# A change to a kernel

A Trainium2 kernel in raw Bass. Each change is traced through the code before it is run; then its result is given, and at the end why.

## The inputs

From the reference program:

~~~python
kernel_name = 'mk_vit_tower_cls_d1_tok_img1024_r4_720e75'
~~~

The reference program's inputs, by name, type and shape:

~~~text
x: float32 [32, 3, 96, 96]
cls_tok: float32 [1, 1, 256]
L0_tok_W: float32 [256, 768]
L0_tok_b: float32 [256]
L0_tok_pos_embd: float32 [1, 36, 256]
L0_attn_Wq: float32 [256, 256]
L0_attn_Wk: float32 [256, 256]
L0_attn_Wv: float32 [256, 256]
L0_attn_Wo: float32 [256, 256]
L0_attn_Wg1: float32 [256, 16]
L0_attn_Wg2: float32 [16, 256]
L0_attn_ln_w: float32 [256]
L0_attn_ln_b: float32 [256]
L0_ffn_gate_weight: float32 [32, 256]
L0_ffn_gate_bias: float32 [32]
L0_ffn_w_gate: float32 [32, 256, 128]
L0_ffn_w_up: float32 [32, 256, 128]
L0_ffn_w_down: float32 [32, 128, 256]
L0_ffn_shared_w_gate: float32 [256, 128]
L0_ffn_shared_w_up: float32 [256, 128]
L0_ffn_shared_w_down: float32 [128, 256]
L0_ffn_anchor_w_gate: float32 [16, 256, 64]
L0_ffn_anchor_w_up: float32 [16, 256, 64]
L0_ffn_anchor_w_down: float32 [16, 64, 256]
~~~

## The kernel

This version passes the check below. Parts that the changes do not touch are left out, as marked.

~~~python
from contextlib import ExitStack
import numpy as np
import concourse.bass as bass
from concourse import mybir
F32 = mybir.dt.float32
I32 = mybir.dt.int32
U32 = mybir.dt.uint32
ALU = mybir.AluOpType
ACT = mybir.ActivationFunctionType
AX = mybir.AxisListType
P = 128
D = 256
KC = D // P
IMAGES, PATCHES = 32, 36
SEQ = PATCHES + 1
TOKENS = IMAGES * SEQ
PC = 3 * 16 * 16 // P
HEADS, HD = 16, 16
TT = 3 * SEQ
TP = 112
TILES = [TT] * (IMAGES // 3) + [IMAGES % 3 * SEQ]
NT = len(TILES)
BLOCKS = [[0, 1], [2, 3], [4, 5], [6, 7], [8, 9], [10]]
NB = len(BLOCKS)
BT = 2 * TT
SIZES = [sum(TILES[t] for t in tiles) for tiles in BLOCKS]
FIRST = [tiles[0] * TT for tiles in BLOCKS]
# ... lines 28 to 30 left out
EXPERTS, GROUPS, TOPK = 32, 4, 6
GE = EXPERTS // GROUPS
ANCHORS = 16
LISTS = EXPERTS + ANCHORS
# ... lines 35 to 39 left out
UP_COLS, ANCHOR_UP_COLS = KC * 2 * HIDDEN, KC * 2 * ANCHOR_HIDDEN
WX, ANCHOR_WX = UP_COLS + D, ANCHOR_UP_COLS + D
ANCHOR_COLS = ANCHORS * ANCHOR_WX
W_COLS = EXPERTS * WX + ANCHOR_COLS
LIST_ROWS = TOKENS
DUMMY_ROW = P + LISTS * LIST_ROWS
ALPHA_COL = D + EXPERTS
TO_ROW = EXPERTS + 1
ROW = ALPHA_COL + 1 + TO_ROW
# ... lines 49 to 88 stand in the diff
          ident_c, cmask_c, turn_c, parity_c, cs_c, before_c, small_c, out):
    with ExitStack() as ctx:
        def sb(name, shape, dt=F32):
            return ctx.enter_context(nc.sbuf_tensor(name, shape, dt))
        def sem(name):
            return ctx.enter_context(nc.semaphore(name))
        W = sb("W", [P, W_COLS])
# ... lines 96 to 134 left out
        spent = sb("spent", [P, spent_words])
# ... lines 136 to 151 left out
        causal = dense(TT)[0:TT]
        cossin = dense(2, SEQ)
        before = dense(P)
# ... lines 155 to 177 stand in the diff
        mv = sb("mv", [P, 3, 2, 2])
        nwt = sb("nwt", [P, 4, 3, 2])
        nwt_i = nwt[:, :, :, :].bitcast(I32)
        scratch = sb("scratch", [P, 560])
        sig = scratch[:, 0:64].rearrange("p (k e) -> p k e", k=2)
        sc = scratch[:, 64:132].rearrange("p (k e) -> p k e", k=2)
        swept = scratch[:, 132:200].rearrange("p (k e) -> p k e", k=2)
        top8 = scratch[:, 200:264].rearrange("p (g e) -> p g e", e=8)
        gs = scratch[:, 264:288].rearrange("p (q g) -> p q g", q=3)
# ... lines 187 to 193 stand in the diff
        unit = sb("unit", [P, 2], U32)
        group_of = sb("group_of", [P, 2])
        chosen = sb("chosen", [P, 2, LISTS])
        base = sb("base", [P, LISTS])
        warm = sb("warm", [P, 1])
        least = sb("least", [P, 2 * GROUPS])
        fifth = sb("fifth", [P, 2])
        magic = sb("magic", [P, 3, 2])
# ... lines 202 to 209 stand in the diff
            v = e_sb[:, at[0]:at[0] + n]
            at[0] += n
            assert at[0] <= 2 * HEADS * TT
            return v
        G = later(GB * ROW).rearrange("p (u r) -> p u r", u=GB)
        GT = later(2 * D).rearrange("p (u k s) -> p u k s", u=2, k=KC)
# ... lines 216 to 231 stand in the diff
        emb_ps, h_emb, ln_ok, xn_ok, xnT_ps, xnT_ok = (sem("emb_ps"), sem("h_emb"), sem("ln_ok"), sem("xn_ok"),
                                                        sem("xnT_ps"), sem("xnT_ok"))
        qk_ps, qk_ok, v_ps, v_ok, wg_ps, wg_ok = (sem("qk_ps"), sem("qk_ok"), sem("v_ps"), sem("v_ok"), sem("wg_ps"),
                                                  sem("wg_ok"))
        gate_ps, gate_ok, rot_ps, rope_ok, qh_ok = sem("gate_ps"), sem("gate_ok"), sem("rot_ps"), sem("rope_ok"), sem("qh_ok")
        en_ps, en_ok, av_ps, og_ok, sq_ok = sem("en_ps"), sem("en_ok"), sem("av_ps"), sem("og_ok"), sem("sq_ok")
        wo_ps, h2_ok, x2_ok, x2T_ps, x2T_ok = (sem("wo_ps"), sem("h2_ok"), sem("x2_ok"), sem("x2T_ps"), sem("x2T_ok"))
        rt_ps, rt_ok, ch_ok, ch_done, rank_ps, slot_ok = (sem("rt_ps"), sem("rt_ok"), sem("ch_ok"), sem("ch_done"),
                                                          sem("rank_ps"), sem("slot_ok"))
        su_ps, ss_ok, sh_ok, sd_ps, hs_ok = sem("su_ps"), sem("ss_ok"), sem("sh_ok"), sem("sd_ps"), sem("hs_ok")
        wide_ok, fold_ps, bias_ok, fold_ok = sem("wide_ok"), sem("fold_ps"), sem("bias_ok"), sem("fold_ok")
        dchain = sem("dchain")
        ini, ini_d = sem("ini"), sem("ini_d")
# ... lines 245 to 256 stand in the diff
        def entry(engine, q, i, top):
            return nc.values_load(table[0:1, q, bass.ds(i, 1)], engines=(engine,), min_val=0, max_val=top,
                                  skip_runtime_bounds_check_because="the table is computed within these bounds")
        def patch_view(b):
            lo = PC * FIRST[b]
# ... lines 262 to 275 left out
        def _(sp):
# ... lines 277 to 284 left out
            def load_patches(b):
                lo = PC * FIRST[b]
                sp.dma_start(patches[:, lo:lo + PC * SIZES[b]], pt[:, lo:lo + PC * SIZES[b]]).then_inc(ld[f"patch{b}"], 16)
            load_patches(1)
            sp.dma_start(w_qkv[:, :, :], wqkv).then_inc(ld["consts"], 16)
            for dst, src in ((turn, turn_c), (parity, parity_c)):
                sp.dma_start(dst[:, :], src).then_inc(ld["consts"], 16)
            sp.dma_start(cossin[:, :, :], cs_c).then_inc(ld["consts"], 16)
            for dst, src in ((w_o, wo), (ln_wb, lnwb), (w_route, gwt), (w_sgu, sgu)):
                sp.dma_start(dst[:, :, :], src).then_inc(ld["rest"], 16)
            for dst, src in ((causal, cmask_c), (before, before_c), (bias_rt, gbias), (w_sd, sd)):
                sp.dma_start(dst[:, :], src).then_inc(ld["rest"], 16)
# ... lines 297 to 309 stand in the diff
            sp.dma_start(of_choice[TT:TP, :, 0:NT - 1, :].rearrange("p c t d -> p c (t d)"),
                         h[TT:TP, 0:NT - 1, :].rearrange("p t d -> p (t d)").unsqueeze(1)
                         .to_broadcast([TP - TT, CHOICES, (NT - 1) * D])).then_inc(ini_d, 16)
            sp.wait_ge(h_emb, NB)
            sp.dma_start(W[:, late[0]:late[1]], wx[:, late[0]:late[1]]).then_inc(ld["late0"], 16)
            sp.wait_ge(h2_ok, NT)
            for p in range(LATE_PIECES):
                width = -(-(late[2] - late[1]) // LATE_PIECES)
                lo = late[1] + p * width
# ... lines 319 to 325 stand in the diff
                if i == FIRST_ROUTED:
                    sp.wait_ge(scat, 16 * NT * TOPK)
# ... lines 328 to 348 stand in the diff
                sp.wait_ge(fin_ok, q + 1)
                sp.dma_start(out_v[:, lo:hi, :], h[0:TP, lo:hi, :]).then_inc(out_st, 16)
            sp.wait_ge(out_st, 16 * len(PIECES[-1]))
        @block.gpsimd
        def _(pool):
            pool.memset(ones[:, :], 1.0).then_inc(ini, 1)
            pool.memset(padrow[:, :], 0.0).then_inc(ini, 1)
            pool.memset(xrow[:, :, ALPHA_COL:ALPHA_COL + 1], ANCHOR_ALPHA)
            pool.iota(token_row[:, 0, :], pattern=[[1, NT]], base=1 - NT, channel_multiplier=OWN_ROWS)
            pool.iota(token_row[:, 1, :], pattern=[[1, NT]], base=1 + TOPK * NT, channel_multiplier=OWN_ROWS).then_inc(ids_ok, 1)
            pool.wait_ge(ids_ok, 1)
            pool.tensor_copy(to_rows[:, :], token_row[:, 0, :]).then_inc(ini, 1)
# ... lines 361 to 369 stand in the diff
                    pool.indirect_dma_start(rows_d, bass.IndirectOffsetOnAxis(ap=slot[0:n, t, j:j + 1], axis=0),
                                            xrow[0:n, t, :], None).then_inc(done, 16)
            for b, tiles in enumerate(BLOCKS[:-2]):
# ... lines 373 to 377 left out
            pool.wait_ge(slot_ok, NB - 1)
            for t in BLOCKS[-2]:
                scatter(t, [0], scat_anchor)
            scatter(NT - 3, [1], scat)
            pool.wait_ge(slot_ok, NB)
# ... lines 383 to 411 stand in the diff
                t, at = BLOCKS[b][i], i * TT
                if b and lo == 0:
                    pe.wait_ge(ld[f"patch{b}"], 16)
# ... lines 415 to 435 left out
            def normed_transposes(b):
# ... lines 437 to 439 left out
                for t in BLOCKS[b]:
                    i, at = within(b, t)
# ... lines 442 to 445 left out
            def project_heads(b):
                n = SIZES[b]
                pe.wait_ge(xnT_ok, b + 1)
                for half in range(2):
                    for c in range(KC):
                        lo = half * D + c * P
# ... lines 452 to 455 left out
            def project_values(b):
                for t in BLOCKS[b]:
                    i, at = within(b, t)
# ... lines 459 to 547 left out
            def rank(b):
                pe.wait_ge(ch_ok, b + 1)
                tiles, bank = BLOCKS[b], B[1]
                if b + 2 < NB:
                    pe.wait_ge(xnT_ok, b + 3)
                for i, t in enumerate(tiles):
                    n, own = TILES[t], slice(i * LISTS, (i + 1) * LISTS)
# ... lines 555 to 562 left out
            def shared_up(b):
# ... lines 564 to 572 left out
                for m in range(2):
                    for k in range(KC):
                        mm = pe.matmul(bank[:, m * BT:m * BT + n], w_sgu[:, k, m * P:(m + 1) * P], x2T[:, k, r:r + n],
                                       start=k == 0, stop=k == KC - 1)
                mm.then_inc(su_ps, 1)
            def shared_down(b):
                pe.wait_ge(sh_ok, b + 1)
                if b == 2:
                    pe.wait_ge(hs_ok, 2)
                elif b > 3:
                    pe.wait_ge(hs_ok, b - 1)
                for t in BLOCKS[b]:
                    (i, at), n = within(b, t), TILES[t]
                    m = pe.matmul(down_bank(b)[0:n, i * D:(i + 1) * D], s_hid[:, b % 2, at:at + n], w_sd[:, :],
                                  start=True, stop=True)
# ... lines 588 to 600 stand in the diff
                if j == -1:
                    embed(0, 0)
                    embed(0, 1)
# ... lines 604 to 618 left out
                own = 1 if j in (2, 3) else 0
# ... lines 620 to 666 left out
            route(NB - 1)
            shared_up(4)
            rank(NB - 1)
# ... lines 670 to 676 stand in the diff
            shared_down(5)
            for _ in range(8):
                pe.matmul(B[3][:, 0:P], ident[:, :], ident[:, :], start=True, stop=True)
            pe.wait_ge(ld["lists"], 16)
            pe.wait_ge(table_ok, 1)
            pe.wait_ge(valid_ok, 1)
            pe.wait_ge(hs_ok, NB - 2)
            def turn_rows(i):
                pe.wait_ge(g_ld[i % GB], 16 * (i // GB + 1))
                for k in range(KC):
# ... lines 687 to 704 stand in the diff
                    pe.wait_ge(ld["late0"], 16)
                    pe.wait_ge(ld["late1"], 16 * LATE_PIECES)
                pe.wait_ge(H_ok, i + 1)
                hid = H if routed(i) else H_anchor
                pe.matmul(B[6 + i % 2][:, 0:D], hid[:, i % 2, :], weights, start=True, stop=True).then_inc(D_ps, 1)
# ... lines 710 to 721 left out
        def _(act):
# ... lines 723 to 761 left out
            def split_heads(b):
                act.wait_ge(rope_ok, b + 1)
                for odd in range(2):
                    m = act.activation(q_two[:, odd, :, 0:SIZES[b]], qk[:, 0:KC, 0:SIZES[b]], ACT.Copy,
                                       scale=parity[:, odd:odd + 1])
# ... lines 767 to 792 left out
            for j in range(0, NB + 1):
                _, ahead, mid, last = stage(j)
# ... lines 795 to 821 left out
            second_copy(NB - 1)
            scores(NB - 1)
            for b in range(3, NB):
# ... lines 825 to 860 stand in the diff
            def mark(ins):
                count[0] += 1
                ins.then_inc(dchain, 1)
# ... lines 864 to 866 left out
            def step(ins):
                until(mark(ins))
# ... lines 869 to 903 left out
            def choose_eight(b):
# ... lines 905 to 912 left out
                for g in range(GROUPS * k):
                    lo = g % GROUPS * GE
# ... lines 915 to 917 left out
                others, own = g0_t.unsqueeze(2).to_broadcast(pair), g0_t.unsqueeze(3).to_broadcast(pair)
# ... lines 919 to 974 left out
            def choice_rows(b):
                t0, k, n = BLOCKS[b][0], len(BLOCKS[b]), TT
                to = xrow[0:n, t0:t0 + k, ALPHA_COL + 1:ALPHA_COL + TO_ROW]
# ... lines 978 to 995 left out
            def choose_and_attend(b, c):
                choose_eight(b)
                here = sweep(b)
                other = row_sums(c)
# ... lines 1000 to 1069 left out
            def rope(b):
# ... lines 1071 to 1073 left out
                r, _ = of_images(rp[:, :, 0:n], b, 2 * KC)
                step(dve.tensor_tensor(r, q, cossin[:, 0, :].unsqueeze(1).unsqueeze(1).to_broadcast(shape), ALU.mult))
                for half in range(2):
# ... lines 1077 to 1079 left out
                    dst, _ = of_images(qk[:, half * KC:(half + 1) * KC, 0:n], b, KC)
# ... lines 1081 to 1132 left out
            def shared_add(b):
                dve.wait_ge(sd_ps, b + 1)
                t0, k, n = BLOCKS[b][0], len(BLOCKS[b]), TILES[BLOCKS[b][0]]
                rows = h[0:n, t0:t0 + k, :]
# ... lines 1137 to 1156 left out
            for j in range(-1, NB + 1):
                coming, ahead, mid, last = stage(j)
# ... lines 1159 to 1201 left out
            E = EXPERTS
            took = [0]
            def tab(n):
                v = tabs[:, took[0]:took[0] + n]
# ... lines 1206 to 1364 stand in the diff
                    n, out, ups = HIDDEN, H, B[2 + i % 2][:, P:2 * P]
# ... lines 1366 to 1392 stand in the diff
                    m = dve.tensor_tensor(h[0:TP, lo:hi, :], h[0:TP, lo:hi, :], parts[:, c, lo:hi, :], ALU.add)
                    if c == CHOICES - 1:
                        m.then_inc(fin_ok, 1)
                if c < CHOICES - 1:
                    step(m)
def host_layout(a):
# ... lines 1399 to 1408 left out
    def lists(gate, up, down):
        n, _, hidden = gate.shape
# ... lines 1411 to 1426 left out
def constants():
    tok = np.arange(TT)
# ... lines 1429 to 1434 left out
    cs = np.tile(cs, (P // HD, 1, 1))
    row = np.arange(P)
    turn = (row[:, None] == (row[None] ^ (HD // 2))).astype(np.float32)
# ... lines 1438 to 1456 stand in the diff
    import concourse.bacc as bacc
    from concourse.bass_utils import run_bass_kernel_spmd
    nc = bacc.Bacc("TRN2", target_bir_lowering=False, num_devices=1)
# ... lines 1460 to 1467 left out
    rows = r.results[0]["out_h"].reshape(TP, NT, D)[:TT].transpose(1, 0, 2).reshape(NT * TT, D)
    return rows[:TOKENS].reshape(IMAGES, SEQ, D)
~~~

## The check

Each version is built for the chip and then run in the instruction-level simulator with its race detector on. The run must end, and the outputs must be finite and agree with the reference within bounds. A version can fail by a data race, a semaphore race, a deadlock, NaN or inf, wrong values, a read of memory that it has not written, or a refusal by the build. The simulator fills memory that was never written with NaN and refuses most reads of bytes that still belong to an earlier tile.

## Change 1, to the kernel above

~~~diff
--- before.py
+++ after.py
@@ -49,40 +49,34 @@
 SUM_ROWS = NT * TP
 OWN_ROWS = CHOICES * NT
 SPARE_ROW = TP * OWN_ROWS + 8
-ROWS_PACKED = -(-TOKENS * TOPK // P)
-LAST_FILLED = TOKENS * TOPK % P
-FULL = -(-(TOKENS * TOPK - EXPERTS * (P - 1)) // P)
-MIXED = ROWS_PACKED - FULL
-EXTRAS = EXPERTS - 1
-ANCHOR_PACKED = -(-TOKENS // P)
-ANCHOR_TILES = ANCHOR_PACKED + ANCHORS - 1
-KINDS = "A" * ANCHOR_TILES + "FFX" * 12 + "XM" * 6 + "XMM" * 13
+FULL = (TOKENS * TOPK - 1) // P
+ANCHOR_FULL = TOKENS // P
+KINDS = "l" * ANCHORS + "a" * ANCHOR_FULL + "F" * FULL + "L" * EXPERTS
 XT = len(KINDS)
 INDEX = [KINDS[:i].count(k) for i, k in enumerate(KINDS)]
-TILE_AXIS, EXTRA_AXIS = 1000, 2000
-RING = D + 1
+SLOTS = FULL + ANCHOR_FULL
+TABLE = SLOTS + LISTS
+ANCHOR_AXIS = 1000
+YB = 27
+RING = 10
 GB = 6
-PL = 3 * EXPERTS + ANCHORS
 def routed(i):
-    return KINDS[i] != "A"
-def summed(i):
-    return KINDS[i] != "F"
-def sums_before(i):
-    return sum(summed(k) for k in range(i))
-def copied_by_act(i):
-    return KINDS[i] != "F"
-def copies_before(i):
-    return sum(copied_by_act(k) == copied_by_act(i) for k in range(i))
-def number_of(i):
-    return {"A": 0, "F": TILE_AXIS, "M": TILE_AXIS + FULL, "X": EXTRA_AXIS}[KINDS[i]] + INDEX[i]
-FIRST_ROUTED = ANCHOR_TILES
+    return KINDS[i] in "FL"
+def found(i):
+    return KINDS[i] in "Fa"
+def place_of(i):
+    return {"F": 0, "a": FULL, "L": SLOTS, "l": SLOTS + EXPERTS}[KINDS[i]] + INDEX[i]
+def list_weights(i):
+    return ANCHOR_COLS + INDEX[i] * WX if routed(i) else INDEX[i] * ANCHOR_WX
+FIRST_ROUTED = KINDS.index("F")
 EARLY_COLS = 19482
-TRI4 = 3 * LISTS
-SMALL = TRI4 + 23
+OF_SLOT = 3 * LISTS
+BASE0, BASE_SLOT = OF_SLOT + SLOTS, OF_SLOT + SLOTS + LISTS
+TRI4 = BASE_SLOT + LISTS
+SPARE = TRI4 + 16 + 5
+SMALL = SPARE + TABLE
 PIECES = [[(0, 4), (4, 8), (8, NT)]] * (CHOICES - 1) + [[(0, 4), (4, 7), (7, 9), (9, 10), (10, NT)]]
-assert KINDS.count("F") == FULL and KINDS.count("M") == MIXED and KINDS.count("X") == EXTRAS
-assert all(KINDS[:i].count("X") >= min(EXTRAS, INDEX[i] + 1) for i in range(XT) if KINDS[i] == "M")
-assert FULL * D <= ANCHOR_COLS and XT <= P
+assert XT <= P and TABLE == XT and SLOTS <= P
 LATE_PIECES = 10
 BIG = 3.0e38
 def build(nc, pt, wt, posr, brow, wqkv, wo, wg1, wg2, lnwb, gwt, gbias, sgu, sd, wx,
@@ -155,23 +149,22 @@
         until_scattered = cut[0]
         xrow = dense(NT, ROW)
         padrow = dense(ROW)
-        mixed = spent[:, 0:MIXED * RING]
-        mixed_rows = mixed.bitcast(I32)
         ident = sb("ident", [P, P])
         turn = sb("turn", [P, P])
         parity = sb("parity", [P, 2])
         ones = sb("ones", [P, P])
         small = sb("small", [P, SMALL])
-        of_lists = small[:, 0:3 * LISTS].rearrange("p (q l) -> p q l", q=3)
-        iota_a, base0, tri4 = small[:, LISTS:LISTS + ANCHORS], small[:, 2 * LISTS:3 * LISTS], small[:, TRI4:TRI4 + 16]
-        pcol, number, of_number, tile_number, spare_row, last_tile, first_w = (small[:, TRI4 + 16 + q:TRI4 + 17 + q]
-                                                                                  for q in range(7))
-        ring = sb("ring", [P, ANCHOR_PACKED * RING])
+        facts = small[:, 0:3 * LISTS].rearrange("p (q l) -> p q l", q=3)
+        iota_a, of_slot = small[:, 2 * LISTS:2 * LISTS + ANCHORS], small[:, OF_SLOT:OF_SLOT + SLOTS]
+        base0, base_slot = small[:, BASE0:BASE0 + LISTS], small[:, BASE_SLOT:BASE_SLOT + LISTS]
+        tri4 = small[:, TRI4:TRI4 + 16]
+        pcol, number = (small[:, TRI4 + 16 + q:TRI4 + 17 + q] for q in range(2))
+        of_column, less_spare = small[:, TRI4 + 18:SPARE], small[:, SPARE:SMALL]
+        ring = sb("ring", [P, RING * D])
         h = sb("h", [P, NT, D])
-        ring_rows = ring[:, :].bitcast(I32)
         token_row = sb("token_row", [P, 2, NT], I32)
         to_rows = sb("to_rows", [P, NT])
-        spare = sb("spare", [P, 2])
+        spare = sb("spare", [P, TABLE])
         e_sb = sb("e_sb", [P, 2 * HEADS * TT])
         energy = e_sb[:, :].rearrange("p (u h t) -> p u h t", u=2, h=HEADS)
         stats = sb("stats", [P, 2, 6])
@@ -187,7 +180,7 @@
         cmp = scratch[:, 288:352].rearrange("p (q k a b) -> p q k a b", q=2, k=2, a=GROUPS)
         rnk = scratch[:, 352:448].rearrange("p (k l) -> p k l", k=2)
         claimed = scratch[:, 448:544].rearrange("p (k l) -> p k l", k=2)
-        table = scratch[0:1, 0:4 * P].bitcast(I32).rearrange("p (q i) -> p q i", q=4)
+        table = scratch[0:1, 0:3 * TABLE].bitcast(I32).rearrange("p (q i) -> p q i", q=3)
         tv = sb("tv", [P, 2, 8])
         ti = sb("ti", [P, 2, 8], U32)
         ai = sb("ai", [P, 2], U32)
@@ -202,8 +195,8 @@
         top_slots = sb("top_slots", [P, 2, 8])
         slot = sb("slot", [P, NT, 8], I32)
         wsum = sb("wsum", [P, 2, 2])
-        whole = sb("whole", [P, 2 * LISTS], I32)
-        tcol = sb("tcol", [P, 24])
+        whole = sb("whole", [P, LISTS], I32)
+        tcol = sb("tcol", [P, 6])
         valid = turn
         at = [0]
         def later(n):
@@ -216,16 +209,19 @@
         S = later(2 * P).rearrange("p (u s) -> p u s", u=2)
         H = later(2 * P).rearrange("p (u s) -> p u s", u=2)
         tabs = e_sb[:, 0:at[0]]
-        edges = later(2 * P).rearrange("p (u s) -> p u s", u=2)
-        H_anchor = edges
+        H_anchor = later(2 * P).rearrange("p (u s) -> p u s", u=2)
         UPW = sb("UPW", [P, 2, UP_COLS])
-        wcol = sb("wcol", [P, XT])
-        tok_full = sb("tok_full", [P, FULL], I32)
-        Y = W[:, 0:FULL * D].rearrange("p (f d) -> p f d", d=D)
+        wcol = scratch[:, 3 * TABLE:3 * TABLE + XT]
+        tok = scratch[:, 4 * TABLE:4 * TABLE + XT].bitcast(I32)
+        def outcome(i):
+            u = i % YB
+            lo = (u if u < RING else u - RING) * D
+            return (ring if u < RING else spent)[:, lo:lo + D]
+        assert (YB - RING) * D <= until_scattered
         parts = W[0:TP, 0:CHOICES * NT * D].rearrange("p (c t d) -> p c t d", c=CHOICES, t=NT)
         B = [ctx.enter_context(nc.psum_tensor(f"B{i}", [P, 512], F32)) for i in range(8)]
-        rows_d = nc.dram_tensor("rows_d", [DUMMY_ROW + 2 * P, ROW], F32).ap()
-        sums_d = nc.dram_tensor("sums_d", [SPARE_ROW + P, D], F32).ap()
+        rows_d = nc.dram_tensor("rows_d", [DUMMY_ROW + P, ROW], F32).ap()
+        sums_d = nc.dram_tensor("sums_d", [SPARE_ROW + TABLE * P, D], F32).ap()
         ld = {n: sem(f"ld_{n}") for n in ["first", "gates", "consts", "rest", "lists", "late0", "late1"] +
               [f"patch{b}" for b in range(1, NB)]}
         chunk = [sem(f"chunk{c}") for c in range(PC)]
@@ -245,12 +241,11 @@
         scat, scat_anchor, empty = sem("scat"), sem("scat_anchor"), sem("empty")
         cols_ok, table_ps, table_ok = sem("cols_ok"), sem("table_ps"), sem("table_ok")
         g_ld = [sem(f"g_ld{u}") for u in range(GB)]
-        edges_ok, valid_ok, mixed_zero = sem("edges_ok"), sem("valid_ok"), sem("mixed_zero")
-        gt_by = {True: sem("gt_by_act"), False: sem("gt_by_dve")}
+        valid_ok, gt_ok = sem("valid_ok"), sem("gt_ok")
         T_ps, U_ps, silu_ok, H_ok, upw_ok, D_ps, Y_ok = (
             sem("T_ps"), sem("U_ps"), sem("silu_ok"), sem("H_ok"), sem("upw_ok"), sem("D_ps"), sem("Y_ok"))
-        meta_ok, acc_ok, ring_ok, ids_ok, spared = sem("meta_ok"), sem("acc_ok"), sem("ring_ok"), sem("ids_ok"), sem("spared")
-        sent_anchor, sent_full, sent_mixed = sem("sent_anchor"), sem("sent_full"), sem("sent_mixed")
+        meta_ok, ids_ok = sem("meta_ok"), sem("ids_ok")
+        sent = [sem(f"sent{u}") for u in range(YB)]
         fin_ld = [[sem(f"fin_ld{c}_{q}") for q in range(len(PIECES[c]))] for c in range(CHOICES)]
         fin_ok, out_st = sem("fin_ok"), sem("out_st")
         block = ctx.enter_context(nc.Block())
@@ -297,13 +292,10 @@
             for b in range(2, NB):
                 load_patches(b)
             sp.wait_ge(ini, 6)
-            of_list = rows_d[0:LISTS * LIST_ROWS, :].rearrange("(l r) n -> r l n", r=LIST_ROWS)
-            for half in range(2):
-                sp.dma_start(of_list[half * P:(half + 1) * P, :, :],
-                             padrow[:, :].unsqueeze(1).to_broadcast([P, LISTS, ROW])).then_inc(empty, 16)
+            of_list = rows_d[P:P + LISTS * LIST_ROWS, :].rearrange("(l r) n -> r l n", r=LIST_ROWS)
+            sp.dma_start(of_list[0:P, :, :], padrow[:, :].unsqueeze(1).to_broadcast([P, LISTS, ROW])).then_inc(empty, 16)
             sp.dma_start(W[:, 0:late[0]], wx[:, 0:late[0]]).then_inc(ld["lists"], 16)
-            for half in range(2):
-                sp.dma_start(rows_d[DUMMY_ROW + half * P:DUMMY_ROW + (half + 1) * P, :], padrow[:, :]).then_inc(ini_d, 16)
+            sp.dma_start(rows_d[DUMMY_ROW:DUMMY_ROW + P, :], padrow[:, :]).then_inc(ini_d, 16)
             of_choice = sums_d[1:1 + TP * OWN_ROWS, :].rearrange("(p c t) d -> p c t d", c=CHOICES, t=NT)
             n = TILES[-1]
             sp.dma_start(of_choice[n:TP, :, NT - 1, :], padrow[n:TP, 0:D].unsqueeze(1).to_broadcast([TP - n, CHOICES, D])).then_inc(ini_d, 16)
@@ -319,7 +311,7 @@
                 hi = min(lo + width, late[2])
                 sp.dma_start(W[:, lo:hi], wx[:, lo:hi]).then_inc(ld["late1"], 16)
             sp.wait_ge(scat_anchor, 16 * NT)
-            sp.wait_ge(ini_d, 16 * 4)
+            sp.wait_ge(ini_d, 16 * 3)
             sp.wait_ge(table_ok, 1)
             sp.wait_ge(av_ps, NT)
             def load_rows(i):
@@ -328,21 +320,23 @@
                 if i >= GB:
                     sp.wait_ge(T_ps, i - GB + 1)
                     sp.wait_ge(meta_ok, i - GB + 1)
-                row = entry(mybir.EngineType.SP, 1, i, DUMMY_ROW + P)
+                row = entry(mybir.EngineType.SP, 1, place_of(i), DUMMY_ROW)
                 sp.dma_start(G[:, i % GB, :], rows_d[bass.ds(row, P), :]).then_inc(g_ld[i % GB], 16)
             def load_part(c):
                 k = c + 1 if c < TOPK else 0
                 for q, (lo, hi) in enumerate(PIECES[k]):
                     sp.dma_start(parts[:, k, lo:hi, :], of_choice[:, c, lo:hi, :]).then_inc(fin_ld[k][q], 16)
+            def landed(first, last):
+                for i in range(max(first, last + 1 - YB), last + 1):
+                    sp.wait_ge(sent[i % YB], 16 * (i // YB + 1))
             for i in range(XT):
                 load_rows(i)
                 if i == XT - 16:
-                    sp.wait_ge(sent_anchor, 16 * ANCHOR_PACKED)
-                    sp.wait_ge(sent_full, 16 * FULL)
+                    landed(0, FIRST_ROUTED - 1)
                     load_part(TOPK)
-            sp.wait_ge(D_ps, XT)
-            sp.wait_ge(sent_mixed, 16 * MIXED)
             for c in range(TOPK):
+                last = XT - TOPK + c
+                landed(FIRST_ROUTED if c == 0 else last, last)
                 load_part(c)
             out_v = out.rearrange("(p t) n -> p t n", t=NT)
             for q, (lo, hi) in enumerate(PIECES[-1]):
@@ -361,9 +355,8 @@
             pool.tensor_copy(xrow[:, :, ROW - 1], token_row[:, 1, :]).then_inc(ini, 1)
             pool.memset(h[:, :, :], 0.0).then_inc(ini, 1)
             pool.memset(v_pad[:, :, :, :], 0.0).then_inc(ini, 1)
-            pool.memset(ring[:, :], 0.0).then_inc(ring_ok, 1)
             pool.wait_ge(ini, 6)
-            pool.wait_ge(empty, 32)
+            pool.wait_ge(empty, 16)
             def scatter(t, choices, done):
                 n = TILES[t]
                 for j in choices:
@@ -383,29 +376,11 @@
             scatter(NT - 1, [0], scat_anchor)
             for t in range(NT - 3, NT):
                 scatter(t, range(2 if t == NT - 3 else 1, CHOICES), scat)
-            pool.wait_ge(hs_ok, NB)
-            pool.memset(spent[:, 0:until_scattered], 0.0).then_inc(mixed_zero, 1)
-            pool.wait_ge(scat_anchor, 16 * NT)
-            pool.wait_ge(scat, 16 * NT * TOPK)
-            pool.wait_ge(ini_d, 16 * 4)
-            pool.memset(spent[:, until_scattered:MIXED * RING], 0.0).then_inc(mixed_zero, 1)
-            def send(rows, src, done):
-                pool.indirect_dma_start(sums_d, bass.IndirectOffsetOnAxis(ap=rows, axis=0), src, None).then_inc(done, 16)
-            for t in range(ANCHOR_PACKED):
-                pool.wait_ge(acc_ok, min(t + ANCHORS, ANCHOR_TILES))
-                if t == ANCHOR_PACKED - 1:
-                    pool.wait_ge(spared, 1)
-                send(ring_rows[:, t * RING + D:(t + 1) * RING], ring[:, t * RING:t * RING + D], sent_anchor)
-            for i in range(FIRST_ROUTED, XT):
-                k = INDEX[i]
-                if KINDS[i] == "F":
-                    pool.wait_ge(Y_ok, k + 1)
-                    send(tok_full[:, k:k + 1], Y[:, k, :], sent_full)
-                if KINDS[i] == "M":
-                    pool.wait_ge(acc_ok, sums_before(i) + 1)
-                    if k == MIXED - 1:
-                        pool.wait_ge(spared, 2)
-                    send(mixed_rows[:, k * RING + D:(k + 1) * RING], mixed[:, k * RING:k * RING + D], sent_mixed)
+            pool.wait_ge(ini_d, 16 * 3)
+            for i in range(XT):
+                pool.wait_ge(Y_ok, i + 1)
+                pool.indirect_dma_start(sums_d, bass.IndirectOffsetOnAxis(ap=tok[:, i:i + 1], axis=0),
+                                        outcome(i), None).then_inc(sent[i % YB], 16)
         @block.tensor
         def _(pe):
             def embed(b, i, lo=0, hi=PC):
@@ -588,13 +563,9 @@
                 m.then_inc(sd_ps, 1)
             def table_rows():
                 pe.wait_ge(cols_ok, 1)
-                for q, column in enumerate((0, 1, 2, 3)):
-                    m = pe.matmul(B[6][0:1, q * P:(q + 1) * P], tcol[:, column:column + 1], ident[:, :], start=True, stop=True)
+                for q in range(3):
+                    m = pe.matmul(B[6][0:1, q * P:(q + 1) * P], tcol[:, 3 + q:4 + q], ident[:, :], start=True, stop=True)
                 m.then_inc(table_ps, 1)
-            def slot_bounds():
-                pe.wait_ge(edges_ok, 1)
-                pe.matmul(B[1][:, 0:2 * P], ones[:, :], edges[:, :, :].rearrange("p a b -> p (a b)"),
-                          start=True, stop=True).then_inc(table_ps, 1)
             for j in range(-1, NB + 1):
                 coming, ahead, mid, last = stage(j)
                 tiles = BLOCKS[mid] if mid is not None else []
@@ -670,7 +641,6 @@
             stay_busy(12, 3, w_sgu)
             table_rows()
             shared_down(3)
-            slot_bounds()
             shared_up(5)
             shared_down(4)
             stay_busy(4, 3, w_sgu)
@@ -687,18 +657,22 @@
                     m = pe.transpose(B[i % 2][:, k * P:(k + 1) * P], G[:, i % GB, k * P:(k + 1) * P], ident[:, :])
                 m.then_inc(T_ps, 1)
             def up(i):
-                pe.wait_ge(gt_by[copied_by_act(i)], copies_before(i) + 1)
-                pe.wait_ge(upw_ok, i + 1)
+                pe.wait_ge(gt_ok, i + 1)
+                if found(i):
+                    pe.wait_ge(upw_ok, 1 + sum(found(k) for k in range(i)))
                 n = 2 if routed(i) else 1
                 for m in range(n):
                     for k in range(KC):
                         at = (k * n + m) * P
-                        mm = pe.matmul(B[2 + i % 2][:, m * P:(m + 1) * P], UPW[:, i % 2, at:at + P], GT[:, i % 2, k, :],
+                        w = UPW[:, i % 2, at:at + P] if found(i) else W[:, list_weights(i) + at:list_weights(i) + at + P]
+                        mm = pe.matmul(B[2 + i % 2][:, m * P:(m + 1) * P], w, GT[:, i % 2, k, :],
                                        start=k == 0, stop=k == KC - 1)
                 mm.then_inc(U_ps, 1)
             def down_weights(i):
                 size, at = (WX, UP_COLS) if routed(i) else (ANCHOR_WX, ANCHOR_UP_COLS)
-                e = entry(mybir.EngineType.PE, 0, i, (W_COLS if routed(i) else ANCHOR_COLS) - size)
+                if not found(i):
+                    return W[:, list_weights(i) + at:list_weights(i) + at + D]
+                e = entry(mybir.EngineType.PE, 0, place_of(i), (W_COLS if routed(i) else ANCHOR_COLS) - size)
                 return W[:, bass.ds(e, size)][:, at:at + D]
             def down(i, weights):
                 if i == FIRST_ROUTED:
@@ -825,36 +799,32 @@
                 shared_silu(b)
             def copy_up(i):
                 size, n = (WX, UP_COLS) if routed(i) else (ANCHOR_WX, ANCHOR_UP_COLS)
-                e = entry(mybir.EngineType.Activation, 0, i, (W_COLS if routed(i) else ANCHOR_COLS) - size)
+                e = entry(mybir.EngineType.Activation, 0, place_of(i), (W_COLS if routed(i) else ANCHOR_COLS) - size)
                 act.copy(UPW[:, i % 2, 0:n], W[:, bass.ds(e, size)][:, 0:n]).then_inc(upw_ok, 1)
-            def turned_copy(i):
-                act.wait_ge(T_ps, i + 1)
-                act.copy(GT[:, i % 2, :, :].rearrange("p k s -> p (k s)"), B[i % 2][:, 0:D]).then_inc(gt_by[True], 1)
             def hidden_silu(i):
                 n = HIDDEN if routed(i) else ANCHOR_HIDDEN
                 act.wait_ge(U_ps, i + 1)
                 act.activation(S[0:n, i % 2, :], B[2 + i % 2][0:n, 0:P], ACT.Silu).then_inc(silu_ok, 1)
             def weigh(i):
+                if i >= YB:
+                    act.wait_ge(sent[i % YB], 16 * (i // YB))
+                elif i == RING:
+                    act.wait_ge(hs_ok, NB)
                 act.wait_ge(D_ps, i + 1)
                 act.wait_ge(meta_ok, i + 1)
-                act.activation(Y[:, INDEX[i], :], B[6 + i % 2][:, 0:D], ACT.Copy, scale=wcol[:, i:i + 1]).then_inc(Y_ok, 1)
+                act.activation(outcome(i), B[6 + i % 2][:, 0:D], ACT.Copy, scale=wcol[:, i:i + 1]).then_inc(Y_ok, 1)
             act.wait_ge(ld["lists"], 16)
             act.wait_ge(table_ok, 1)
-            copy_up(0)
-            copy_up(1)
-            turned_copy(0)
-            turned_copy(1)
             for i in range(XT):
                 if i + 2 == FIRST_ROUTED:
                     act.wait_ge(ld["late0"], 16)
                     act.wait_ge(ld["late1"], 16 * LATE_PIECES)
                 hidden_silu(i)
-                if i + 2 < XT:
+                if i + 2 < XT and found(i + 2):
                     copy_up(i + 2)
-                    if copied_by_act(i + 2):
-                        turned_copy(i + 2)
-                if i >= 1 and KINDS[i - 1] == "F":
+                if i >= 1:
                     weigh(i - 1)
+            weigh(XT - 1)
         @block.vector
         def _(dve):
             count = [0]
@@ -1206,159 +1176,64 @@
                 took[0] += n
                 assert took[0] <= tabs.shape[1]
                 return v
-            starts, ends, total, of_tile, mine = tab(PL), tab(PL), tab(E), tab(E), tab(PL)
-            facts = tab(4 * PL).rearrange("p (q l) -> p q l", q=4)
-            offset, many, shifted, slot_tile = (facts[:, q, :] for q in range(4))
-            held, begin, end, full, lead, behind = tab(LISTS), tab(LISTS), tab(LISTS), tab(E), tab(LISTS), tab(LISTS)
-            new, away, some, rounded, over, span, own = (tab(LISTS), tab(LISTS), tab(LISTS), tab(E), tab(E), tab(ANCHORS),
-                                                         tab(LISTS))
+            held, full, starts, ends, mine, rest, high, low, far = (tab(LISTS) for _ in range(9))
             picked = tab(3 * LISTS).rearrange("p (q l) -> p q l", q=3)
-            R, M, X, A = (slice(q * E, q * E + (E if q < 3 else ANCHORS)) for q in range(4))
             LR, LA = slice(0, E), slice(E, LISTS)
-            ones_of = ones[:, 0:E]
-            def pack(q):
-                return tcol[:, q:q + 1]
-            (weight_c, row_c, at_c, place_c, w_c, col_c, base_c, lo_c, count_c, behind_c, tile_c, used_c, early_c, hi_c,
-             shift_c, from_c, to_c, first_c, last_c, t_c) = (pack(q) for q in range(20))
-            dve.scalar_tensor_tensor(total, base[:, LR], -1.0, base0[:, LR], ALU.add, ALU.subtract)
-            step(dve.scalar_tensor_tensor(held[:, LA], base[:, LA], -1.0, base0[:, LA], ALU.add, ALU.subtract))
-            dve.tensor_scalar(whole[:, 0:E], total, 1.0, None, ALU.mult)
-            step(dve.tensor_tensor_scan(end[:, LA], ones[:, 0:ANCHORS], held[:, LA], 0.0, ALU.mult, ALU.add))
-            dve.tensor_scalar(whole[:, 0:E], whole[:, 0:E], 7, None, ALU.logical_shift_right)
-            step(dve.tensor_tensor(begin[:, LA], end[:, LA], held[:, LA], ALU.subtract))
-            step(dve.tensor_copy(full, whole[:, 0:E]))
-            dve.scalar_tensor_tensor(held[:, LR], full, -float(P), total, ALU.mult, ALU.add)
-            step(dve.tensor_tensor_scan(ends[:, R], ones_of, full, float(TILE_AXIS), ALU.mult, ALU.add))
-            dve.tensor_copy(first_c, ends[:, E - 1:E])
-            dve.tensor_scalar(some, held, 0.0, None, ALU.is_gt)
-            dve.tensor_tensor(starts[:, R], ends[:, R], full, ALU.subtract)
-            step(dve.tensor_tensor_scan(end[:, LR], ones_of, held[:, LR], 0.0, ALU.mult, ALU.add))
-            dve.tensor_scalar(rounded, end[:, LR], end[:, E - 1:E], float(P - LAST_FILLED), ALU.is_equal, ALU.mult)
-            dve.tensor_copy(whole[:, E - 1:LISTS - 1], begin[:, LA])
-            dve.tensor_scalar(whole[:, LISTS:LISTS + ANCHORS], end[:, LA], float(P - 1), None, ALU.add)
-            step(dve.tensor_tensor(begin[:, LR], end[:, LR], held[:, LR], ALU.subtract))
-            step(dve.tensor_tensor(rounded, rounded, end[:, LR], ALU.add))
-            dve.tensor_copy(whole[:, 0:E - 1], rounded[:, 0:E - 1])
-            step(dve.tensor_copy(whole[:, LISTS - 1:LISTS], rounded[:, E - 1:E]))
-            step(dve.tensor_scalar(whole[:, 0:LISTS + ANCHORS], whole[:, 0:LISTS + ANCHORS], 7, None, ALU.logical_shift_right))
-            dve.memset(lead[:, 0:1], 0.0)
-            dve.memset(new[:, 0:1], 0.0)
-            dve.tensor_copy(of_tile[:, 0:E - 1], whole[:, 0:E - 1])
-            dve.tensor_copy(of_tile[:, E - 1:E], whole[:, LISTS - 1:LISTS])
-            dve.tensor_copy(span, whole[:, LISTS:LISTS + ANCHORS])
-            step(dve.tensor_copy(lead[:, 1:LISTS], whole[:, 0:LISTS - 1]))
-            dve.tensor_tensor(new[:, 1:LISTS], lead[:, 1:LISTS], lead[:, 0:LISTS - 1], ALU.is_equal)
-            dve.scalar_tensor_tensor(away, lead, -float(P), begin, ALU.mult, ALU.add)
-            dve.scalar_tensor_tensor(over, of_tile, -float(P), rounded, ALU.mult, ALU.add)
-            dve.tensor_tensor(span, span, lead[:, LA], ALU.subtract)
-            dve.tensor_scalar(starts[:, M], lead[:, LR], first_c, None, ALU.add)
-            step(dve.tensor_scalar(ends[:, M], of_tile, first_c, None, ALU.add))
-            dve.scalar_tensor_tensor(own[:, LR], new[:, LR], -1.0, away[:, LR], ALU.add, ALU.mult)
-            dve.scalar_tensor_tensor(own[:, LA], new[:, LA], -1.0, away[:, LA], ALU.add, ALU.mult)
-            dve.scalar_tensor_tensor(over, over, 0.0, some[:, LR], ALU.is_gt, ALU.mult)
-            step(dve.tensor_tensor(span, span, some[:, LA], ALU.mult))
-            dve.tensor_tensor_scan(shifted[:, M], new[:, LR], own[:, LR], 0.0, ALU.mult, ALU.add)
-            dve.tensor_tensor_scan(shifted[:, X], new[:, LR], own[:, LR], 0.0, ALU.mult, ALU.add)
-            dve.tensor_tensor_scan(shifted[:, A], new[:, LA], own[:, LA], 0.0, ALU.mult, ALU.add)
-            dve.tensor_tensor_scan(ends[:, X], ones_of, over, float(EXTRA_AXIS), ALU.mult, ALU.add)
-            step(dve.tensor_tensor_scan(ends[:, A], ones[:, 0:ANCHORS], span, 0.0, ALU.mult, ALU.add))
-            dve.tensor_tensor(starts[:, X], ends[:, X], over, ALU.subtract)
-            step(dve.tensor_tensor(starts[:, A], ends[:, A], span, ALU.subtract))
-            dve.memset(shifted[:, R], 0.0)
-            dve.memset(slot_tile[:, 0:2 * E], 0.0)
-            dve.tensor_tensor(slot_tile[:, A], lead[:, LA], starts[:, A], ALU.subtract)
-            dve.tensor_scalar(slot_tile[:, X], ends[:, M], -float(TILE_AXIS + FULL), None, ALU.add)
-            dve.scalar_tensor_tensor(offset[:, R], starts[:, R], float(P), held[:, LR], ALU.mult, ALU.subtract)
-            dve.tensor_scalar(t_c, first_c, float(P), None, ALU.mult)
-            dve.scalar_tensor_tensor(offset[:, X], of_tile, -float(P), begin[:, LR], ALU.mult, ALU.add)
-            dve.tensor_copy(many[:, R], total)
-            dve.tensor_copy(many[:, M], held[:, LR])
-            dve.tensor_copy(many[:, X], held[:, LR])
-            dve.tensor_copy(many[:, A], held[:, LA])
-            step(dve.tensor_scalar(mine, ends, number, None, ALU.is_gt))
-            dve.tensor_scalar(offset[:, M], begin[:, LR], t_c, None, ALU.add)
-            dve.scalar_tensor_tensor(offset[:, A], slot_tile[:, A], -float(P), begin[:, LA], ALU.mult, ALU.add)
+            of_lists = valid[:, SLOTS:TABLE]
+            def ones_of(n):
+                return ones[:, 0:n]
+            dve.scalar_tensor_tensor(held, base[:, :], -1.0, base0, ALU.add, ALU.subtract)
+            step(dve.scalar_tensor_tensor(whole[:, :], base[:, :], -1.0, base0, ALU.add, ALU.subtract))
+            step(dve.tensor_scalar(whole[:, :], whole[:, :], 7, None, ALU.logical_shift_right))
+            step(dve.scalar_tensor_tensor(full, whole[:, :], 1.0, ones_of(LISTS), ALU.mult, ALU.mult))
+            dve.tensor_tensor_scan(ends[:, LR], ones_of(E), full[:, LR], 0.0, ALU.mult, ALU.add)
+            step(dve.tensor_tensor_scan(ends[:, LA], ones_of(ANCHORS), full[:, LA], float(ANCHOR_AXIS), ALU.mult, ALU.add))
+            dve.tensor_scalar(high, held, float(P), None, ALU.min)
+            dve.scalar_tensor_tensor(rest, full, -float(P), held, ALU.mult, ALU.add)
+            step(dve.tensor_tensor(starts, ends, full, ALU.subtract))
+            dve.scalar_tensor_tensor(facts[:, 1, :], starts, -float(P), base_slot, ALU.mult, ALU.add)
+            step(dve.scalar_tensor_tensor(mine, ends, number, ones_of(LISTS), ALU.is_gt, ALU.mult))
             step(dve.scalar_tensor_tensor(mine, starts, number, mine, ALU.is_le, ALU.mult))
-            dve.tensor_tensor(own[:, LR], mine[:, R], mine[:, M], ALU.add)
-            dve.tensor_copy(own[:, LA], mine[:, A])
-            dve.reduce_sum(used_c, mine, axis=AX.X)
-            step(dve.tensor_tensor(facts, facts, mine.unsqueeze(1).to_broadcast([P, 4, PL]), ALU.mult))
-            dve.tensor_tensor(own[:, LR], own[:, LR], mine[:, X], ALU.add)
-            step(dve.reduce_sum(tcol[:, 7:11], facts, axis=AX.X))
-            dve.tensor_tensor(lo_c, lo_c, of_number, ALU.add)
-            step(dve.tensor_tensor(picked, of_lists, own.unsqueeze(1).to_broadcast([P, 3, LISTS]), ALU.mult))
-            dve.scalar_tensor_tensor(hi_c, lo_c, 1.0, count_c, ALU.mult, ALU.add)
-            dve.tensor_scalar(early_c, lo_c, 0.0, None, ALU.is_lt)
-            dve.scalar_tensor_tensor(tile_c, tile_c, tile_number, used_c, ALU.add, ALU.mult)
-            step(dve.reduce_sum(tcol[:, 4:7], picked, axis=AX.X))
-            dve.tensor_scalar(hi_c, hi_c, float(P), None, ALU.min)
-            dve.tensor_scalar(place_c, tile_c, last_tile, float(RING), ALU.add, ALU.mult)
-            dve.tensor_scalar(used_c, used_c, -float(DUMMY_ROW + P), float(DUMMY_ROW + P), ALU.mult, ALU.add)
-            step(dve.tensor_scalar(weight_c, w_c, first_w, None, ALU.add))
-            step(dve.scalar_tensor_tensor(shift_c, hi_c, -1.0, behind_c, ALU.mult, ALU.subtract))
-            dve.tensor_scalar(at_c, col_c, float(D), None, ALU.add)
-            step(dve.scalar_tensor_tensor(shift_c, shift_c, float(P), early_c, ALU.add, ALU.mult))
-            dve.tensor_tensor(base_c, base_c, used_c, ALU.add)
-            step(dve.tensor_tensor(shift_c, shift_c, behind_c, ALU.add))
-            dve.scalar_tensor_tensor(from_c, lo_c, 0.0, shift_c, ALU.max, ALU.add)
-            dve.tensor_tensor(to_c, hi_c, shift_c, ALU.add)
-            step(dve.tensor_tensor(t_c, lo_c, shift_c, ALU.add))
-            dve.tensor_tensor(row_c, base_c, t_c, ALU.subtract).then_inc(cols_ok, 1)
-            dve.tensor_scalar(edges[:, 0, :], ident[:, :], from_c, None, ALU.mult)
-            dve.tensor_scalar(edges[:, 1, :], ident[:, :], to_c, None, ALU.mult).then_inc(edges_ok, 1)
+            step(dve.tensor_tensor(picked, facts, mine.unsqueeze(1).to_broadcast([P, 3, LISTS]), ALU.mult))
+            dve.tensor_tensor(low, high, rest, ALU.subtract)
+            step(dve.reduce_sum(tcol[:, 0:3], picked, axis=AX.X))
+            dve.tensor_tensor(tcol[:, 3:6], tcol[:, 0:3], of_column, ALU.add).then_inc(cols_ok, 1)
+            dve.scalar_tensor_tensor(of_lists, high, pcol, ones_of(LISTS), ALU.is_gt, ALU.mult)
+            dve.scalar_tensor_tensor(valid[:, 0:FULL], of_slot[:, 0:FULL], ends[:, E - 1:E], ones_of(FULL), ALU.is_lt, ALU.mult)
+            dve.scalar_tensor_tensor(valid[:, FULL:SLOTS], of_slot[:, FULL:SLOTS], ends[:, LISTS - 1:LISTS], ones_of(ANCHOR_FULL),
+                                     ALU.is_lt, ALU.mult)
+            step(dve.tensor_scalar(far, held, -float(P), 0.0, ALU.add, ALU.max))
+            dve.tensor_tensor(table[0:1, 1, SLOTS:TABLE], far[0:1, :], base0[0:1, :], ALU.add)
+            step(dve.scalar_tensor_tensor(of_lists, low, pcol, of_lists, ALU.is_le, ALU.mult))
+            dve.memset(H_anchor[:, :, :], 0.0)
+            dve.scalar_tensor_tensor(spare[:, :], valid[:, 0:TABLE], -1.0, less_spare, ALU.add, ALU.mult).then_inc(valid_ok, 1)
+            dve.wait_ge(table_ps, 1)
+            dve.tensor_copy(table[0:1, :, 0:SLOTS], B[6][0:1, 0:3 * P].rearrange("p (q i) -> p q i", q=3)[:, :, 0:SLOTS]).then_inc(table_ok, 1)
             shared_mult(3)
-            dve.wait_ge(table_ps, 1)
-            dve.tensor_copy(table, B[6][0:1, 0:4 * P].rearrange("p (q i) -> p q i", q=4)).then_inc(table_ok, 1)
             shared_add(2)
             shared_mult(4)
-            dve.wait_ge(table_ps, 2)
-            step(dve.tensor_scalar(edges[:, :, :].rearrange("p a b -> p (a b)"), B[1][:, 0:2 * P], pcol, None, ALU.is_gt))
-            step(dve.tensor_tensor(valid[:, :], edges[:, 1, :], edges[:, 0, :], ALU.subtract))
-            dve.memset(H_anchor[:, :, :], 0.0).then_inc(valid_ok, 1)
             shared_add(3)
             shared_mult(5)
             shared_add(4)
             shared_add(5)
             dve.wait_ge(table_ok, 1)
             dve.wait_ge(valid_ok, 1)
-            def sum_tile(i):
-                if KINDS[i] == "M":
-                    k = INDEX[i] * RING
-                    return mixed[:, k:k + D], mixed_rows[:, k + D:k + RING]
-                top = (MIXED if routed(i) else ANCHOR_PACKED) * RING - RING
-                k = entry(mybir.EngineType.DVE, 3, i, top)
-                sums, rows = (mixed, mixed_rows) if routed(i) else (ring, ring_rows)
-                return sums[:, bass.ds(k, D)], rows[:, bass.ds(k + D, 1)]
-            tiles = {}
             def columns(i):
-                at = entry(mybir.EngineType.DVE, 2, i, ALPHA_COL)
-                if summed(i):
-                    tiles[i] = sum_tile(i)
-                return at
+                if KINDS[i] == "F":
+                    return entry(mybir.EngineType.DVE, 2, place_of(i), ALPHA_COL)
+                return D + INDEX[i] if routed(i) else ALPHA_COL
             def take_columns(i, at):
-                mask = valid[:, i:i + 1]
+                mask, other = valid[:, place_of(i):place_of(i) + 1], spare[:, place_of(i):place_of(i) + 1]
+                weight = bass.ds(at, 1) if KINDS[i] == "F" else slice(at, at + 1)
                 dve.wait_ge(T_ps, i + 1)
-                dve.tensor_tensor(wcol[:, i:i + 1], G[:, i % GB, bass.ds(at, 1)], mask, ALU.mult)
-                to = G[:, i % GB, TO_ROW:ROW][:, bass.ds(at, 1)]
-                if summed(i):
-                    if KINDS[i] != "A" and INDEX[i] == 0:
-                        dve.wait_ge(mixed_zero, 2)
-                    if i > 0:
-                        dve.wait_ge(meta_ok, i)
-                    rows = tiles[i][1]
-                    dve.scalar_tensor_tensor(rows, to, mask, rows, ALU.mult, ALU.add).then_inc(meta_ok, 1)
-                else:
-                    dve.tensor_copy(tok_full[:, INDEX[i]:INDEX[i] + 1], to).then_inc(meta_ok, 1)
+                dve.tensor_tensor(wcol[:, i:i + 1], G[:, i % GB, weight], mask, ALU.mult)
+                dve.scalar_tensor_tensor(tok[:, i:i + 1], G[:, i % GB, TO_ROW:ROW][:, weight], mask, other,
+                                         ALU.mult, ALU.add).then_inc(meta_ok, 1)
             def turned_copy(i):
-                dve.wait_ge(U_ps, i - 1)
-                dve.tensor_copy(GT[:, i % 2, :, :].rearrange("p k s -> p (k s)"), B[i % 2][:, 0:D]).then_inc(gt_by[False], 1)
-            def accumulate(i):
-                dve.wait_ge(D_ps, i + 1)
-                dve.wait_ge(meta_ok, i + 1)
-                if sums_before(i) > 0:
-                    dve.wait_ge(acc_ok, sums_before(i))
-                sums = tiles[i][0]
-                dve.scalar_tensor_tensor(sums, B[6 + i % 2][:, 0:D], wcol[:, i:i + 1], sums, ALU.mult, ALU.add).then_inc(acc_ok, 1)
+                dve.wait_ge(T_ps, i + 1)
+                if i >= 2:
+                    dve.wait_ge(U_ps, i - 1)
+                dve.tensor_copy(GT[:, i % 2, :, :].rearrange("p k s -> p (k s)"), B[i % 2][:, 0:D]).then_inc(gt_ok, 1)
             def hidden(i):
                 dve.wait_ge(silu_ok, i + 1)
                 if routed(i):
@@ -1366,27 +1241,16 @@
                 else:
                     n, out, ups = ANCHOR_HIDDEN, H_anchor, B[2 + i % 2][ANCHOR_HIDDEN:P, 0:P]
                 dve.tensor_tensor(out[0:n, i % 2, :], S[0:n, i % 2, :], ups, ALU.mult).then_inc(H_ok, 1)
-            def spare_slots(rows):
-                step(dve.tensor_scalar(spare[:, 0:1], rows, 0.0, spare_row, ALU.is_equal, ALU.mult))
-                dve.tensor_tensor(rows, spare[:, 0:1], rows, ALU.add).then_inc(spared, 1)
-            dve.wait_ge(ring_ok, 1)
             for i in range(2):
+                turned_copy(i)
                 take_columns(i, columns(i))
             for i in range(XT):
                 if i + 2 < XT:
                     at = columns(i + 2)
                 hidden(i)
                 if i + 2 < XT:
+                    turned_copy(i + 2)
                     take_columns(i + 2, at)
-                    if not copied_by_act(i + 2):
-                        turned_copy(i + 2)
-                if i >= 1 and summed(i - 1):
-                    accumulate(i - 1)
-                if i == FIRST_ROUTED:
-                    dve.wait_ge(meta_ok, FIRST_ROUTED)
-                    spare_slots(ring_rows[:, ANCHOR_PACKED * RING - 1:ANCHOR_PACKED * RING])
-            accumulate(XT - 1)
-            spare_slots(mixed_rows[:, MIXED * RING - 1:MIXED * RING])
             for c in range(CHOICES):
                 for q, (lo, hi) in enumerate(PIECES[c]):
                     dve.wait_ge(fin_ld[c][q], 16)
@@ -1438,19 +1302,20 @@
     parity = (row[:, None] // HD % 2 == np.arange(2)[None]).astype(np.float32)
     before = np.triu(np.ones((P, P), np.float32), 1)
     small = np.zeros((P, SMALL), np.float32)
-    small[:, 0:LISTS] = [e * WX if e < EXPERTS else (e - EXPERTS) * ANCHOR_WX for e in range(LISTS)]
-    small[:, LISTS:2 * LISTS] = np.minimum(np.arange(LISTS), EXPERTS)
-    small[:, 2 * LISTS:3 * LISTS] = P + np.arange(LISTS) * LIST_ROWS
+    n = np.arange(LISTS)
+    slot = np.array([p if p < FULL else p - FULL if p < SLOTS else 0 for p in range(P)])
+    small[:, 0:LISTS] = [e * WX if e < EXPERTS else (e - EXPERTS) * ANCHOR_WX for e in n]
+    small[:, 2 * LISTS:3 * LISTS] = np.minimum(n, EXPERTS)
+    small[:, OF_SLOT:OF_SLOT + SLOTS] = slot[0:SLOTS] + ANCHOR_AXIS * (np.arange(SLOTS) >= FULL)
+    small[:, BASE0:BASE0 + LISTS] = P + n * LIST_ROWS
+    small[:, BASE_SLOT:BASE_SLOT + LISTS] = P + n[None] * LIST_ROWS + P * slot[:, None] - DUMMY_ROW
     small[:, TRI4:TRI4 + 16] = np.tril(np.ones((GROUPS, GROUPS)), -1).ravel()
     small[:, TRI4 + 16] = row
-    number = np.array([number_of(i) if i < XT else -1 for i in row], np.float32)
-    small[:, TRI4 + 17] = number
-    small[:, TRI4 + 18] = [0 if i >= XT or KINDS[i] == "X" else -P * number[i] for i in row]
-    last = np.array([ANCHOR_PACKED - 1 if i < XT and KINDS[i] == "A" else MIXED - 1 for i in row], np.float32)
-    small[:, TRI4 + 19] = [(number[i] if i < XT and KINDS[i] == "A" else 0) - last[i] for i in row]
-    small[:, TRI4 + 21] = last
-    small[:, TRI4 + 20] = SPARE_ROW + row
-    small[:, TRI4 + 22] = [ANCHOR_COLS if i < XT and KINDS[i] != "A" else 0 for i in row]
+    small[:, TRI4 + 17] = [p if p < FULL else ANCHOR_AXIS + slot[p] if p < SLOTS else -1 for p in row]
+    small[:, TRI4 + 18] = np.where(row < FULL, ANCHOR_COLS, 0)
+    small[:, TRI4 + 19] = DUMMY_ROW
+    small[:, TRI4 + 20] = D
+    small[:, SPARE:SMALL] = -(SPARE_ROW + np.arange(TABLE)[None] * P + row[:, None])
     return dict(ident_c=np.eye(P, dtype=np.float32), cmask_c=causal, turn_c=turn, parity_c=parity, cs_c=cs.astype(np.float32),
                 before_c=before, small_c=small)
 def kernel(**inputs):
~~~

### Trace

1. Hunks in order.
- Constants: FULL = 7103//128 = 55, ANCHOR_FULL = 9, KINDS = 16 l, 9 a, 55 F, 32 L; XT = 112, SLOTS = 64, TABLE = 112, FIRST_ROUTED = 25, YB = 27, RING = 10.
- SBUF: new views of `small`, `ring` [P, 2560], `spare` [P, 112]; `table`, `wcol`, `tok` in `scratch`; `outcome(i)` in `ring` or `spent`.
- DRAM: `rows_d` loses P rows, `sums_d` gains spare rows.
- Semaphores: `gt_ok`, `sent[0..26]`; `empty` 16, `ini_d` 48.
- SP: one padding DMA, `landed`, no `D_ps` wait.
- Pool: one scatter per tile; memsets removed.
- PE: three table matmuls into B[6], static weights for l and L tiles.
- ACT: `weigh` on every tile, `copy_up` on found tiles.
- DVE: new table code, all `turned_copy`.
- Host: new `small`.

2. Scratch layout. `table` is words 0..335, `wcol` 336..447, `tok` 448..559, which ends at 560, the width. The DVE itself now writes `table[0:1, 1, SLOTS:TABLE]`, words 176..223 of partition 0, over `swept` and `top8`. `wcol` and `tok` cover `cmp`, `rnk`, `claimed`. The earlier users are in left-out lines; many `step` waits precede the write. The old `table` write to the same words sat behind `table_ps`. Open as a minor risk.

3. Is an unwritten table entry read? `table[:, :, 0:64]` comes from B[6]; q = 1 at 64..111 from the DVE add. q = 0 is read only for found tiles, place below 64. q = 2 only for F, place below 55. q = 1 everywhere. All covered. `table_ok` fires on the later copy, and the add is followed by a `step`.

4. Rows read. An l or L tile starts at `base0 + far`, far = max(held − 128, 0). If held ≥ 128 it reads the last 128 filled rows, all scattered. Otherwise it reads the first 128 rows, which `of_list[0:P]` pads, now offset by P. A found slot p reads `base_slot − P*starts + DUMMY_ROW` = P + l·1184 + 128·(slot − start). For anchors `starts` carries ANCHOR_AXIS = 1000, while `base_slot` uses `slot` = p − FULL without the axis. Suspicion: the anchor row is off by 128·1000.

5. Test of step 4. `ends[:, LA]` is scanned from `float(ANCHOR_AXIS)`, so the first anchor list has starts = 1000. `facts[:, 1, :]` = starts·(−128) + base_slot. On the host, `base_slot` = P + n·1184 + P·slot[:, None] − DUMMY_ROW, with `slot` = p − 55 for p in 55..63. The axis is added only in `OF_SLOT` and in `number` (`ANCHOR_AXIS + slot[p]`). For p = 55, if list l = 32 owns it: row = −128000 + 128 + 37888 + 0 − DUMMY_ROW + DUMMY_ROW = −89984. DUMMY_ROW = 128 + 56832 = 56960, and the largest `base0` is 128 + 47·1184 = 55776. With at most 8 more tiles, +1024, every owned anchor slot gives a negative row: at most 55776 + 1024 − 128000 < 0.

6. Is any anchor slot owned? `mine` = (ends > number)·(starts ≤ number), number = 1000 + slot. It is nonzero only where an anchor list has full ≥ 1, that is held ≥ 128. There are 1184 tokens over 16 anchor lists, a mean of 74. One list must take 128 or more tokens, 1.7 times the mean. If none does, all nine `a` tiles get `tcol[:, 0:3]` = 0, row = DUMMY_ROW, weight column 0, and valid = (1000 + s < 1000) = 0. The fault is then dormant. The choice of anchor (`ai`, `iota_a`, `unit`, `group_of`) is in left-out lines. With a learned or random-weight choice an uneven split reaching 128 is plausible, since patch tokens share a common direction; with a hash of the token it is not. If owned, `load_rows` at i = 16 uses a negative row with the runtime bounds check skipped, and the DMA reads outside `rows_d`.

7. `upw_ok` counts. ACT runs `copy_up(i + 2)` for found tiles only, first at i = 14 for tile 16; `up(16)` waits for 1, `up(79)` for 64. The overwrite of `UPW[i % 2]` follows `hidden_silu(i)`, which waited `U_ps ≥ i + 1`. Closed by that wait.

8. PSUM reuse. B[i % 2]: `turned_copy(i)` waits `T_ps` and `U_ps ≥ i − 1` for GT. `turn_rows(i + 2)` must follow the copy; `up(i)` waits `gt_ok ≥ i + 1`, and the PE loop order is left out. B[6 + i % 2]: `down(i)` waits `H_ok ≥ i + 1`, hence `silu_ok ≥ i + 1`. ACT order is silu(i), copy_up, weigh(i − 1), so silu(i) follows weigh(i − 2) in the FIFO queue. The increment of silu(i) comes after that read, at the same distance as before for F tiles.

9. `outcome` slots. u < 10 in `ring`, 10..26 in `spent[0:4352]`, asserted below `until_scattered`, whose value is left out. `weigh(10)` waits `hs_ok ≥ NB`, the wait the removed memset had. `weigh(27)` waits `sent[0] ≥ 16`, `weigh(111)` waits `sent[3] ≥ 64`. One DMA is in flight per semaphore. Pool reads `tok` behind `Y_ok`, which follows `meta_ok ≥ i + 1`.

10. `landed`. At i = 96, tiles 0..24 wait `sent[i] ≥ 16`; by then later increments exist, in order per slot, because each reuse waits for the one before. A detector may still accept this as a monotone chain. For c = 0, last = 106: tiles 80..106; tiles 25..79 are implied by slot reuse. For c = 5, tile 111.

11. Is part c complete early? `load_part(0)` reads all of choice 0 while tiles 107..111 (experts 27..31) still scatter. This is safe in value only if choices are in ascending expert order: choice c has an expert ≤ 26 + c. `top_slots` suggests an order by slot row, typically a descending max8, and `choice_rows` is left out. If descending, choice 0 is the highest expert and the load races; an indirect scatter may also be counted against all of `sums_d`. The passing code loaded part TOPK only after `sent_full` and before mixed sends, so overlap with scatters existed there. Unresolved.

12. `parts` over W without `D_ps ≥ XT`. `parts` takes 7·11·256 = 19712 columns. Part TOPK goes to k = 0, columns 0..2815, anchor weights, done after tile 24 landed. Part c goes to k = c + 1, up to column 19712. With WX = 768 and ANCHOR_WX = 512, ANCHOR_COLS = 8192; column 19712 reaches expert 14. L tiles past 106 use experts 27 and up, from column 28928. No overlap.

13. Operands. `scalar_tensor_tensor` with int32 `whole` in or out converts; all SBUF inputs start at partition 0. Same-engine dependencies: `high` and `rest` precede a `step`; `low` precedes the `reduce_sum` step; `far` is stepped; `of_lists` is stepped before `spare`. Spare rows SPARE_ROW + place·128 + p are unique and inside `sums_d`. Semaphores grow by about 18, under the 256 on the core, of which some are reserved. `W`, `tok_full`, `wcol` changes are small.

14. Weighing. The missing ANCHOR_AXIS in the anchor rows is a definite arithmetic fault, met at tile 16, before any final load, provided an anchor list holds 128 tokens. It would show as an out-of-bounds read of `rows_d`. The early `load_part` race of step 11 is possible and comes later. The forecast is an access out of bounds.

Verdict before the run: it reads memory that it has not written, or goes out of bounds (chance of passing: 27 in 100).

### Result

The version read memory that it had not written, or went out of bounds.

~~~text
OOBError: RegAP byte_offset=4179067904 out of bounds for memref rows_d with byte size max_offset=73529344
~~~

## Trying a fix

Step 5 found this: 4179067904 is -115899392 as a signed 32-bit number, which is row -89984 at 1288 bytes per row of `rows_d`, its p = 55, list 32 case. The `BASE_SLOT` values must carry `ANCHOR_AXIS` for anchor slots to cancel the axis in `starts`.

~~~diff
--- before.py
+++ after.py
@@ -1309,5 +1309,6 @@
     small[:, OF_SLOT:OF_SLOT + SLOTS] = slot[0:SLOTS] + ANCHOR_AXIS * (np.arange(SLOTS) >= FULL)
     small[:, BASE0:BASE0 + LISTS] = P + n * LIST_ROWS
-    small[:, BASE_SLOT:BASE_SLOT + LISTS] = P + n[None] * LIST_ROWS + P * slot[:, None] - DUMMY_ROW
+    axis = ANCHOR_AXIS * ((row >= FULL) & (row < SLOTS))
+    small[:, BASE_SLOT:BASE_SLOT + LISTS] = P + n[None] * LIST_ROWS + P * (slot + axis)[:, None] - DUMMY_ROW
     small[:, TRI4:TRI4 + 16] = np.tril(np.ones((GROUPS, GROUPS)), -1).ravel()
     small[:, TRI4 + 16] = row
~~~

With 128000 added on partitions 55 to 63, slot 55 of list 32 starts at row 38016, and each later slot steps by 128 inside its list. The values stay exact in fp32, and routed slots are unchanged. No wait or space changes. The remaining risk is what the stop hid: `load_part(0)` beside the last scatters needs choices in ascending expert order, which `base=1 - NT` makes likely. Chance of passing: 77 in 100.

The patched version passed the check.

The run confirms that the row now stays inside `rows_d` and that the outputs agree; the patched version was not run on a chip. The patch cures the fault in the host table and gives up no overlap and no part of the change. The axis could instead be taken out on the DVE side, in the anchor columns of `facts[:, 1, :]`. That the choices ascend by expert rests on left-out lines and was not tested alone.

## Why change 1 failed

The rule comes from the code: where `starts` carries an axis, the host term combined with it to form a row must carry the same axis, unless the device code takes the axis out. Before the change the rows of the full routed tiles kept to it: the scan began at `float(TILE_AXIS)`, and the host stored `-P * number[i]`, where `number` includes that axis. The anchor scan then began at 0.0 and needed none.

A chip would be harmed (not run): the intended rows are never read, and the Trainium skill, Debugging Trainium Hangs, names an invalid DMA address as the likely cause of an aborted DMA.

The trace in hindsight. The forecast before the first run was right, and step 5 decided it. Step 6 rested on left-out lines and a guess; the result shows that list 32 held at least 128 tokens.

Step 11 is loose in one clause: the old code loaded part TOPK before its wait on `sent_mixed`, but nothing ordered that load before the first mixed send.

Steps 2, 8, 9 and 11 also rested on left-out lines. The early `load_part` of step 11, which the trace left unresolved, stands unchanged in the patched version; the race detector raised nothing there and the values agreed, so the check does not show it to be a fault.

To carry over. When a change puts an axis offset into a scan's start value and a host table is combined with it to form a DMA row, work one entry of each kind in numbers and check that the offset cancels. Where the runtime bounds check is skipped, compare the result with the declared `min_val` and `max_val`.
